# A change to a kernel

A Trainium2 kernel in Tile for eight cores. Each change is traced through the code before it is run; then its result is given, and at the end why.

## The inputs

From the reference program:

~~~python
kernel_name = 'mk_decoder_preln_d1_seqx_r4_babcd8'
~~~

The reference program's inputs, by name, type and shape, before any split over the cores:

~~~text
x: bfloat16 [2, 1024, 256]
ctx_768: bfloat16 [2, 77, 192]
L0_attn_Wq: bfloat16 [256, 256]
L0_attn_Wk: bfloat16 [256, 256]
L0_attn_Wv: bfloat16 [256, 256]
L0_attn_Wo: bfloat16 [256, 256]
L0_attn_pek: bfloat16 [513, 16]
L0_attn_pev: bfloat16 [513, 16]
L0_xattn_Wq: bfloat16 [256, 1024]
L0_xattn_Wk: bfloat16 [192, 1024]
L0_xattn_Wv: bfloat16 [192, 1024]
L0_xattn_Wo: bfloat16 [1024, 256]
L0_xattn_bo: bfloat16 [256]
L0_ffn_wg: bfloat16 [256, 8]
L0_ffn_W: bfloat16 [8, 256, 256]
L0_ffn_b: bfloat16 [8, 256]
~~~

## The kernel

This version passes the check below. Parts that the changes do not touch are left out, as marked.

~~~python
import contextlib
import concourse.bass as bass
import concourse.tile as tile
from concourse import mybir
from concourse.bass import AP
BF = mybir.dt.bfloat16
F32 = mybir.dt.float32
U32 = mybir.dt.uint32
ALU = mybir.AluOpType
ACTF = mybir.ActivationFunctionType
AX = mybir.AxisListType
NEG = -1.0e30
def input_shard_spec():
    return {
        "x": ("core_a", None, None),
        "ctx_768": ("core_a", None, None),
    }
def sap(t, off, dims):
    return AP(t.tensor, t.offset + off, [list(t.ap[0])] + [list(d) for d in dims])
def raw(t):
    return t.tensor if hasattr(t, "tensor") else t
def kernel(tc, ins, outs):
# ... lines 23 to 26 left out
    D = 256
    groups = [list(range(8))]
    with contextlib.ExitStack() as es:
        cst = es.enter_context(tc.tile_pool(name="cst", bufs=1))
        wrk = es.enter_context(tc.tile_pool(name="wrk", bufs=2))
        drm = es.enter_context(tc.tile_pool(name="drm", bufs=1, space=bass.MemoryType.DRAM))
        psA = es.enter_context(tc.tile_pool(name="psA", bufs=1, space=bass.MemoryType.PSUM))
        rot = {"S": 0, "T": 0, "D": 0, "L": 0}
        held = set()
        def turn(k, n):
            v = rot[k]
            while k == "S" and v in held:
                v = (v + 1) % n
            rot[k] = (v + 1) % n
            return v
        def bank(b, dt=F32):
            return psA.tile([128, 512 if dt is F32 else 1024], dt, tag="b%d%s" % (b, "f" if dt is F32 else "h"),
                            name="bk%d" % b, offset=2048 * b)
        def two(s):
            return psA.tile([128, 1024], F32, tag="two%d" % s, name="two%d" % s, offset=4096 * s)
        def ps2():
            return two(turn("S", 3))
        def pair(hold=False):
            s = turn("S", 3)
            if hold:
                held.add(s)
            return bank(2 * s), bank(2 * s + 1)
        def pst():
            return bank(6 + turn("T", 2), BF)
        def pst32():
            return bank(6 + turn("T", 2))
        def pd():
            return two(turn("D", 2))
        spare = [4, 5, 6, 7]
        def pl32():
            return bank(spare[turn("L", len(spare))])
        def plb():
            return bank(spare[turn("L", len(spare))], BF)
        ET = mybir.EngineType
# ... lines 66 to 68 left out
        att_cm = tc.tile_pool(name="att", bufs=1)
# ... lines 70 to 72 left out
        def load(name, shp, src, eng=None):
            t = cst.tile(shp, BF, name=name)
            return t, (eng or nc.sync).dma_start(out=t[:], in_=src)
        pek = ins["L0_attn_pek"]
        pev = ins["L0_attn_pev"]
        x_own = cst.tile([128, 2, D], BF, name="x_own")
        def load_own(a, eng, jj):
            eng.dma_start(out=x_own[:, a, :], in_=AP(raw(x), (jj * 16 + 512 * a) * D, [[64 * D, 8], [D, 16], [1, D]]))
# ... lines 81 to 83 left out
        x_all = cst.tile([128, 8, D], BF, name="x_all")
        xflat = x[0, :, :]
        def load_x(hf):
            nc.sync.dma_start(out=x_all[:, 4 * hf:4 * hf + 4, :],
                              in_=xflat[512 * hf:512 * hf + 512, :].rearrange("(t p) d -> p t d", p=128))
        load_x(0)
        load_x(1)
        PK = drm.tile([400, 16], BF, name="PK")
        nc.sync.dma_start(out=PK[0:63, :], in_=AP(raw(pek), 0, [[0, 63], [1, 16]]))
        nc.sync.dma_start(out=PK[63:391, :], in_=pek[0:328, :])
        wqT = cst.tile([128, 2, D], BF, name="wqT")
        nc.sync.dma_start_transpose(out=wqT[:], in_=ins["L0_attn_Wq"][:, :])
        wkT = cst.tile([128, 2, D], BF, name="wkT")
        nc.sync.dma_start_transpose(out=wkT[:], in_=ins["L0_attn_Wk"][:, :])
        T2 = cst.tile([128, 384], BF, name="T2")
# ... lines 99 to 101 left out
        pev0h, _ = load("pev0h", [128, 1], AP(raw(pev), 0, [[0, 8], [1, 16], [1, 1]]))
        def sel(out, base, pattern, mult, op, fill=0.0):
            nc.gpsimd.affine_select(out=out, in_=out, compare_op=op, fill=fill, base=base, pattern=pattern,
                                    channel_multiplier=mult)
        Qbd = att.tile([128, 2, 16, 16, 8], BF, name="Qbd")
        Qrl = att.tile([128, 2, 2, 16, 8, 8], BF, name="Qrl")
        def mm2(out, lhsT, rhs, start, stop=True):
            for z in range(2):
                nc.tensor.matmul(out=out[64 * z:64 * z + 64], lhsT=lhsT[:, 64 * z:64 * z + 64], rhs=rhs, start=start,
                                 stop=stop, skip_group_check=True)
        def mm1(out, lhsT, rhs, start, stop=True):
            nc.tensor.matmul(out=out, lhsT=lhsT, rhs=rhs, start=start, stop=stop, skip_group_check=True)
        def tr2(out, in_):
            for z in range(2):
                nc.tensor.transpose(out=out[64 * z:64 * z + 64], in_=in_[:, 64 * z:64 * z + 64], identity=ident[:])
        idX = cst.tile([128, 8, 8, 16], BF, name="idX")
        warm = cst.tile([128, 512], BF, name="warm")
        nc.vector.memset(warm[:], 0.0)
        ident = cst.tile([128, 128], BF, name="ident")
# ... lines 121 to 126 left out
        e16 = cst.tile([128, 16], F32, name="e16")
        nc.vector.reduce_sum(out=e16[:], in_=sap(ident, 0, [[1, 16], [16, 8]]), axis=AX.X)
        f8 = cst.tile([128, 8], F32, name="f8")
        nc.vector.reduce_sum(out=f8[:], in_=sap(ident, 0, [[16, 8], [1, 16]]), axis=AX.X)
        bmask = cst.tile([128, 8], BF, name="bmask")
        nc.gpsimd.memset(bmask[:], 1.0)
        mstrip = cst.tile([128, 112], BF, name="mstrip")
# ... lines 134 to 137 left out
        cmask = cst.tile([128, 64], BF, name="cmask")
        nc.gpsimd.tensor_copy(out=cmask[:], in_=mstrip[:, bass.ds(48 - 16 * jj_p, 64)])
        pek0c = cst.tile([128, 1], F32, name="pek0c")
        pek0f = cst.tile([128, 1], F32, name="pek0f")
        nc.gpsimd.tensor_copy(out=pek0f[:], in_=pek0h[:])
        nc.gpsimd.tensor_scalar(out=pek0c[:], in0=pek0f[:], scalar1=0.25, scalar2=None, op0=ALU.mult)
        rm3 = cst.tile([128, 8, 16], F32, name="rm3")
        nc.gpsimd.memset(rm3[:], 1.0)
        sel(rm3[:], 0, [[-1, 8], [-8, 16]], 1, ALU.is_equal)
        rmask = cst.tile([128, 8], F32, name="rmask")
        rowsel = cst.tile([128, 16], BF, name="rowsel")
# ... lines 149 to 151 left out
        zt = cst.tile([128, 16], BF, name="zt")
        nc.gpsimd.memset(zt[:], 0.0)
        DV = drm.tile([512, 16], BF, name="DV")
        nc.gpsimd.dma_start(out=DV[0:128, :], in_=zt[:])
        nc.gpsimd.dma_start(out=DV[384:512, :], in_=zt[:])
        dpev = cst.tile([128, 2, 16], BF, name="dpev")
        Tp = cst.tile([128, 2, 320], BF, name="Tp")
        k2 = cst.tile([128, 8, 154], BF, name="k2")
        woC = cst.tile([128, 4, 256], BF, name="woC")
        eps = cst.tile([128, 1], F32, name="eps")
        nc.vector.memset(eps[:], 1e-5)
        wps = ps2()
        def keep_warm(n):
            for k in range(8 * n):
                nc.tensor.matmul(out=wps[:, 0:64], lhsT=warm[:, 0:128], rhs=warm[:, 0:64], start=True, stop=True)
# ... lines 167 to 169 left out
        NP = 6
        ring = [att.tile([128, 1024], BF, name="P%d" % k) for k in range(NP)]
        Pb = []
        for t, (hh, i) in enumerate(seq):
            n, nb = 64 * (i + 1), (i + 2) // 2
            if T0 <= t < T1 and (hh == 0 or i % 2):
                P = ring[t % NP]
            else:
                P = att.tile([128, nb * 128], BF, name="Q%d" % t)
# ... lines 179 to 181 left out
        def ln_sum(xin, t):
            s6 = wrk.tile([128, 6], F32, tag="bnst", name="bnst", bufs=4)
            nc.vector.bn_stats(out=s6[:], in_=xin[:, t, :])
            return s6
        def ln_var(s6, t, mv):
            nc.vector.bn_aggr(out=mv[:, t, :], in_=s6[:])
        def ln_stat(xin, t, mv):
            ln_var(ln_sum(xin, t), t, mv)
        def ln_rstd(t0, t1, mv, rstd):
            lnv = wrk.tile([128, 8], F32, tag="lnv", name="lnv")
            nc.scalar.activation(out=lnv[:, t0:t1], in_=mv[:, t0:t1, 1], func=ACTF.Ln, bias=eps[:])
            nc.scalar.activation(out=rstd[:, t0:t1], in_=lnv[:, t0:t1], func=ACTF.Exp, scale=-0.5)
        def ln_apply(o, i, mean, rstd):
            nc.vector.tensor_scalar(out=o, in0=i, scalar1=mean, scalar2=rstd, op0=ALU.subtract, op1=ALU.mult)
        def transpose_x(xn, t0, m, xT, ev):
            p = pst()
            for ic in range(2):
                for t in range(m):
                    nc.tensor.transpose(out=p[:, (ic * m + t) * 128:(ic * m + t + 1) * 128],
                                        in_=xn[:, t0 + t, ic * 128:(ic + 1) * 128], identity=ident[:])
            ev(out=xT[:, :, t0 * 128:(t0 + m) * 128],
               in_=p[:, 0:2 * m * 128].rearrange("p (c t) -> p c t", c=2))
        mvo = cst.tile([128, 2, 2], F32, name="mvo")
        rso = cst.tile([128, 2], F32, name="rso")
        xo = cst.tile([128, 2, D], BF, name="xo")
        mva = cst.tile([128, 8, 2], F32, name="mva")
        rsa = cst.tile([128, 8], F32, name="rsa")
        nma = cst.tile([128, 8], F32, name="nma")
        xa = cst.tile([128, 8, D], BF, name="xa")
        xaT = cst.tile([128, 2, 1024], BF, name="xaT")
        xoT = cst.tile([128, 2, 256], BF, name="xoT")
        qT = cst.tile([128, 2, 256], BF, name="qT")
        kT = cst.tile([128, 2, 1024], BF, name="kT")
        def hot(p, n):
            for _ in range(n):
                nc.tensor.matmul(out=p[:, 0:512], lhsT=warm[:, 0:128], rhs=warm[:], start=True, stop=True)
        def transpose_g(t0):
            p = pst()
            for ic in range(2):
                for t in range(2):
                    tr2(p[:, (ic * 2 + t) * 128:(ic * 2 + t + 1) * 128], xa[:, t0 + t, ic * 128:(ic + 1) * 128])
            nc.scalar.copy(out=xaT[:, :, t0 * 128:(t0 + 2) * 128],
                           in_=p[:, 0:512].rearrange("p (c t) -> p c t", c=2))
            yield
        def apply_x(t, act=False):
            if act:
                nc.scalar.activation(out=xa[:, t, :], in_=x_all[:, t, :], func=ACTF.Identity,
                                     bias=nma[:, t:t + 1], scale=rsa[:, t:t + 1])
            else:
                ln_apply(xa[:, t, :], x_all[:, t, :], mva[:, t, 0:1], rsa[:, t:t + 1])
        def negmean_x(t0, t1):
            n = t1 - t0
            nc.vector.scalar_tensor_tensor(out=nma[:, t0:t0 + n], in0=mva[:, t0:t0 + n, 0], scalar=-1.0,
                                           in1=rsa[:, t0:t0 + n], op0=ALU.mult, op1=ALU.mult)
        def keys(hh, k0, k1, heat=0):
            pk = pst32()
            hot(pk, heat)
            for ic in range(2):
                mm2(pk[:, 0:k1 - k0], wkT[:, ic, hh * 128:(hh + 1) * 128], xaT[:, ic, k0:k1], ic == 0, ic == 1)
            yield
            nc.scalar.activation(out=kT[:, hh, k0:k1], in_=pk[:, 0:k1 - k0], func=ACTF.Identity, bias=pek0c[:], scale=0.25)
        def q_block(hh, i0, i1, eng):
            eng.tensor_tensor(out=Qbd[:, hh, i0:i1].rearrange("p i r h -> p (i r) h"),
                              in0=sap(qT, hh * 256 + i0 * 16, [[1, 16 * (i1 - i0)], [0, 8]]),
                              in1=sap(bmask, 0, [[0, 16 * (i1 - i0)], [1, 8]]), op=ALU.mult)
        def q_rel(h0, ps):
            for h in range(h0, h0 + 4):
                mm2(ps[:, (h - h0) * 256:(h - h0 + 1) * 256], idX[:, h].rearrange("p a b -> p (a b)"), qT[:, 0, :], True)
        def q_mask(h0, i0, i1):
            n = i1 - i0
            for rho in range(2):
                nc.vector.tensor_tensor(out=Qrl[:, rho, 0, i0:i1, :, h0:h0 + 4],
                                        in0=sap(qr[h0 // 4], i0 * 16 + rho * 8, [[16, n], [1, 8], [256, 4]]),
                                        in1=sap(bmask, 7, [[0, n], [-1, 8], [0, 4]]), op=ALU.mult)
# ... lines 256 to 289 left out
        nc.scalar.copy(out=qT[:].rearrange("p a b -> p (a b)"), in_=pq[:])
# ... lines 291 to 321 left out
        PT = att.tile([128, 9 * 16, 128], BF, name="PT")
        Ls = [cst.tile([128, 16], F32, name="Ls%d" % hh) for hh in range(2)]
        rsb = cst.tile([128, 16, 4, 16], BF, name="rsb")
        csb = cst.tile([128, 2, 2, 256], BF, name="csb")
        vsb = cst.tile([128, 8 * 256 + 32], BF, name="vsb")
        gbuf = cst.tile([128, 6 * 256 + 32], BF, name="gbuf")
        st = {}
        def pt_at(hh, kb, i):
            return (kb * 16 + i if hh == 0 else (8 - kb) * 16 + 15 - i) * 128
        def half():
            if "half" in st:
                return st.pop("half")
            s = turn("S", 3)
            st["half"] = 2 * s + 1
            return 2 * s
        def scores(t, heat=0):
            hh, i = seq[t]
            n = 64 * (i + 1)
            if n <= 512:
                b = half()
                S = bank(b)
            else:
                b = None
                S = ps2()
# ... lines 346 to 364 left out
        def rowmax(t):
            hh, i = seq[t]
            n = 64 * (i + 1)
            nm = wrk.tile([128, 1], F32, tag="nm", name="nm", bufs=4)
            nc.vector.tensor_reduce(out=nm[:], in_=st[t][:, 0:n], axis=AX.X, op=ALU.max, negate=True)
            st[t] = (st[t], nm)
        def expo(t):
            hh, i = seq[t]
            n = 64 * (i + 1)
            S, nm = st[t]
            P = Pb[t]
            nc.scalar.activation(out=P[:, 0:n], in_=S[:, 0:n], func=ACTF.Exp, bias=nm[:],
                                 accum_out=Ls[hh][:, i:i + 1])
            st[t] = P
        def transp(t):
            hh, i = seq[t]
            nb = (i + 2) // 2
            P = st[t]
            if T0 <= t < T1:
                nc.sync.dma_start_transpose(
                    out=sap(PT, pt_at(hh, 0, i), [[(1 - 2 * hh) * 2048, nb], [1, 128]]), in_=P[:, 0:nb * 128])
                return
            tp = bank(st["bank", t], BF) if t >= 30 else pst()
            for kb in range(nb):
                if t >= 28:
                    nc.tensor.transpose(out=tp[:, kb * 128:(kb + 1) * 128], in_=P[:, kb * 128:(kb + 1) * 128],
                                        identity=ident[:])
                else:
                    tr2(tp[:, kb * 128:(kb + 1) * 128], P[:, kb * 128:(kb + 1) * 128])
            st[t] = tp
        def evac(t):
            hh, i = seq[t]
            nb = (i + 2) // 2
            if T0 <= t < T1:
                return
            tp = st.pop(t)
            nc.vector.tensor_copy(out=sap(PT, pt_at(hh, 0, i), [[(1 - 2 * hh) * 2048, nb], [1, 128]]),
               in_=tp[:, 0:nb * 128].rearrange("p (b q) -> p b q", q=128))
        sg = {}
        def content(hh, CR, g, kbs, first, lo=0, hi=16, base=None):
            base = g * 256 if base is None else base
            for kb in kbs:
                i0 = max(2 * kb, lo)
                for c in range(4):
                    h1 = g * 4 + c
                    h = hh * 8 + h1
                    nc.tensor.matmul(out=CR[32 * c:32 * c + 32, base + 16 * i0:base + 16 * hi],
                                     lhsT=vsb[:, kb * 256 + h * 16:kb * 256 + h * 16 + 32],
                                     rhs=sap(PT, pt_at(hh, kb, i0) + h1, [[(1 - 2 * hh) * 128, hi - i0], [8, 16]]),
                                     start=(first and kb == kbs[0]), stop=True, skip_group_check=True)
# ... lines 415 to 431 left out
        def rt_view(t, o, m):
            return t[:, o:o + 64 * m].rearrange("p (a m s h) -> p a m s h", a=4, m=m, s=2)
        zs = [cst.tile([128, 1024], F32, name="zs%d" % hh) for hh in range(2)]
        rL = [cst.tile([128, 16], F32, name="rL%d" % hh) for hh in range(2)]
        dC = [cst.tile([128, 16, 16], BF, name="dC%d" % hh) for hh in range(2)]
        dR = [cst.tile([128, 16, 8], BF, name="dR%d" % hh) for hh in range(2)]
        def inv_l(hh, lo, hi):
            nc.vector.reciprocal(out=rL[hh][:, lo:hi], in_=Ls[hh][:, lo:hi])
        def diag_l(hh, lo, hi, eng):
            n = hi - lo
            eng.tensor_tensor(out=dC[hh][:, lo:hi, :], in0=sap(rL[hh], lo, [[1, n], [0, 16]]),
                              in1=sap(rowsel, 0, [[0, n], [1, 16]]), op=ALU.mult)
            eng.tensor_tensor(out=dR[hh][:, lo:hi, :], in0=sap(rL[hh], lo, [[1, n], [0, 8]]),
                              in1=sap(rmask, 0, [[0, n], [1, 8]]), op=ALU.mult)
        def norm_c(hh, Z, lo, hi, mm=mm2):
            for g in range(2):
                mm(Z[:, g * 256 + lo * 16:g * 256 + hi * 16],
                    sg["selC"][:, 4 * g:4 * g + 4, :].rearrange("p a b -> p (a b)"),
                    dC[hh][:, lo:hi].rearrange("p a b -> p (a b)"), True)
        def norm_r(hh, Z, lo, hi, mm=mm2):
            for r4 in range(4):
                mm(Z[:, r4 * 128 + lo * 8:r4 * 128 + hi * 8],
                    sg["selR"][:, 4 * r4:4 * r4 + 4, :].rearrange("p a b -> p (a b)"),
                    dR[hh][:, lo:hi].rearrange("p a b -> p (a b)"), True)
        def zcols(t, o, lo, hi):
            return sap(t, o + lo * 16, [[256, 2], [1, (hi - lo) * 16]])
        def zrows(t, o, lo, hi):
            return sap(t, o + lo * 8, [[128, 4], [1, (hi - lo) * 8]])
        def finish_con(hh, C, co, cs, lo, hi):
            nc.vector.tensor_tensor(out=csb[:, hh, :, lo * 16:hi * 16], in0=sap(C, co, [[cs, 2], [1, (hi - lo) * 16]]),
                                    in1=zcols(zs[hh], 0, lo, hi), op=ALU.mult)
        def finish_rel(hh, R, ro, rs, lo, hi, h0=0, h1=8):
            n = hi - lo
            nc.vector.tensor_tensor(out=sap(rsb, hh * 512 + h0 * 64 + lo, [[16, 4], [1, n], [64, h1 - h0]]),
                                    in0=sap(R, ro + h0, [[rs, 4], [8, n], [1, h1 - h0]]),
                                    in1=sap(zs[hh], 512 + lo * 8 + h0, [[128, 4], [8, n], [1, h1 - h0]]), op=ALU.mult)
        def finish_values(hh, C, co, cs, R, ro, rs, lo, hi):
            finish_con(hh, C, co, cs, lo, hi)
            finish_rel(hh, R, ro, rs, lo, hi)
        def values0():
# ... lines 472 to 475 left out
            Z = pst32()
# ... lines 477 to 480 left out
            Z = pst32()
# ... lines 482 to 485 left out
            CC, CR = pst32(), pst32()
# ... lines 487 to 500 left out
        def values_in(k0):
            pv = pst32()
            for kb in range(2):
                for ic in range(2):
                    mm2(pv[:, kb * 256:(kb + 1) * 256], xaT[:, ic, (k0 + kb) * 128:(k0 + kb + 1) * 128],
                        W["wvT"][:, ic, :], ic == 0, ic == 1)
            yield
            (nc.scalar.copy, nc.vector.tensor_copy)[k0 // 2 % 2](out=vsb[:, k0 * 256:(k0 + 2) * 256], in_=pv[:])
        QR1 = wrk.tile([128, 8, 256], BF, tag="QR1", name="QR1", bufs=1)
        def rel_half1(h0):
            ps = pst32()
            for h in range(h0, h0 + 2):
                mm2(ps[:, (h - h0) * 256:(h - h0 + 1) * 256], idX[:, h].rearrange("p a b -> p (a b)"), qT[:, 1, :], True)
            yield
            (nc.scalar.copy, nc.vector.tensor_copy)[h0 // 2 % 2](out=QR1[:, h0:h0 + 2, :].rearrange("p a b -> p (a b)"), in_=ps[:])
        def rel_mask1():
            for i4 in range(12, -1, -4):
                q_block(1, i4, i4 + 4, nc.gpsimd)
                for rho in range(2):
                    nc.gpsimd.tensor_tensor(out=Qrl[:, rho, 1, i4:i4 + 4],
                                            in0=sap(QR1, i4 * 16 + rho * 8, [[16, 4], [1, 8], [256, 8]]),
                                            in1=sap(bmask, 7, [[0, 4], [-1, 8], [0, 8]]), op=ALU.mult)
        W = {}
        wfT = cst.tile([128, 2, 8, 256], BF, name="wfT")
        WD = drm.tile([256, 256], BF, name="WD")
        def late_loads():
            for nm in ("wv", "wo"):
                W[nm + "T"] = cst.tile([128, 2, D], BF, name=nm + "T")
# ... lines 529 to 533 left out
            W["ctx_n"] = cst.tile([77, 192], BF, name="ctx_n")
            nc.sync.dma_start(out=W["ctx_n"][:], in_=ctx[0, :, :])
            for nm in ("L0_xattn_Wk", "L0_xattn_Wv"):
                yield
                t = cst.tile([128, 2, 1024], BF, name=nm)
# ... lines 539 to 541 left out
        def late_loads2():
            W["wq2"], _ = load("wq2", [128, 2, 1024], ins["L0_xattn_Wq"].rearrange("(c p) o -> p c o", p=128))
            W["wg"], _ = load("wg", [128, 2, 8], ins["L0_ffn_wg"].rearrange("(c p) e -> p c e", p=128))
            W["bff"], _ = load("bff", [8, 256], ins["L0_ffn_b"][:, :])
            bo = ins["L0_xattn_bo"]
            W["bo_b"], _ = load("bo_b", [128, 256], AP(raw(bo), 0, [[0, 128], [1, 256]]))
            W["wo2"], _ = load("wo2", [128, 8, 256], ins["L0_xattn_Wo"].rearrange("(c p) f -> p c f", p=128))
        def tables():
            selR = cst.tile([128, 16, 32], BF, name="selR")
            nc.gpsimd.tensor_copy(out=selR[:], in_=sap(rowsel, 0, [[1, 16], [0, 32]]))
            selC = cst.tile([128, 8, 32], BF, name="selC")
            nc.gpsimd.tensor_copy(out=selC[:], in_=sap(rmask, 0, [[1, 8], [0, 32]]))
            sg.update(rowsel=rowsel, selR=selR, selC=selC)
            nc.gpsimd.memset(gbuf[:, 1536:1568], 0.0)
            nc.gpsimd.dma_start(out=gbuf[:, 0:1536].rearrange("p (w e) -> p w e", w=6),
                                in_=AP(DV.tensor, DV.offset + (768 - 256 * jj_p), [[16, 128], [1024, 6], [1, 256]]))
        def wo_tables():
            for c in range(4):
                nc.sync.dma_start(out=woC[32 * c:32 * c + 16, :, :],
                                  in_=AP(WD.tensor, WD.offset + c * 16 * 256, [[256, 16], [64 * 256, 4], [1, 256]]))
                nc.sync.dma_start(out=woR[32 * c:32 * c + 16, :, :],
                                  in_=AP(WD.tensor, WD.offset, [[256, 16], [16 * 256, 16], [1, 256]]))
        def ctx_tables():
            ctx_n = W["ctx_n"]
            tp = pst()
            ctxT = cst.tile([128, 2, 77], BF, name="ctxT")
            W.update(ctxT=ctxT)
            nc.tensor.transpose(out=tp[:, 0:77], in_=ctx_n[:, 0:128], identity=ident[0:77, 0:77])
            nc.tensor.transpose(out=tp[0:64, 128:205], in_=ctx_n[:, 128:192], identity=ident[0:77, 0:77])
            yield
            nc.scalar.copy(out=ctxT[:, 0, :], in_=tp[:, 0:77])
            nc.scalar.copy(out=ctxT[0:64, 1, :], in_=tp[0:64, 128:205])
        def ctx_keys(p0, b=None):
            ctxT, wk2 = W["ctxT"], W["L0_xattn_Wk"]
            pk = pst32() if b is None else bank(b)
            for pr in range(p0, p0 + 2):
                o = (pr - p0) * 128
                mm2(pk[:, o:o + 77], wk2[:, 0, pr * 128:(pr + 1) * 128], ctxT[:, 0, :], True, False)
                mm2(pk[:, o:o + 77], wk2[0:64, 1, pr * 128:(pr + 1) * 128], ctxT[0:64, 1, :], False)
            yield
            pkv = pk[:].rearrange("p (a b) -> p a b", b=128)
            for e in range(2):
                nc.scalar.mul(out=k2[64 * e:64 * e + 64, p0:p0 + 2, 77 * e:77 * e + 77],
                              in_=pkv[64 * e:64 * e + 64, 0:2, 0:77], mul=0.125)
        v2 = cst.tile([77, 16, 65], BF, name="v2")
        nc.gpsimd.memset(v2[:, :, 64:65], 1.0)
        def ctx_values(nn, b=None, ev=nc.scalar.copy):
            ctxT, wv2 = W["ctxT"], W["L0_xattn_Wv"]
            pv = pst32() if b is None else bank(b)
            nc.tensor.matmul(out=pv[0:77, :], lhsT=ctxT[:, 0, :], rhs=wv2[:, 0, nn * 512:(nn + 1) * 512],
                             start=True, stop=False)
            nc.tensor.matmul(out=pv[0:77, :], lhsT=ctxT[0:64, 1, :], rhs=wv2[0:64, 1, nn * 512:(nn + 1) * 512],
                             start=False, stop=True)
            yield
            ev(out=v2[:, nn * 8:nn * 8 + 8, 0:64], in_=pv[0:77, :].rearrange("p (h d) -> p h d", d=64))
        def order_tables():
            myk = cst.tile([128, 8, 16], F32, name="myk")
# ... lines 599 to 601 left out
            kp = cst.tile([128, 1], F32, name="kp")
            kdiv = cst.tile([128, 8], F32, name="kdiv")
            nc.gpsimd.iota(kdiv[:], pattern=[[48, 8]], base=0, channel_multiplier=1,
                           allow_small_or_imprecise_dtypes=True)
            kdm = cst.tile([128, 8], F32, name="kdm")
# ... lines 607 to 611 left out
            ktab = cst.tile([128, 8, 8], F32, name="ktab")
# ... lines 613 to 616 left out
            kk = cst.tile([128, 8], F32, name="kk")
            nc.gpsimd.tensor_copy(out=kk[:], in_=ktab[:].rearrange("p c k -> p (c k)")[:, bass.ds(8 * pid_p, 8)])
            nc.gpsimd.tensor_scalar(out=kk[:], in0=kk[:], scalar1=kp[:], scalar2=None, op0=ALU.add)
            bef = cst.tile([128, 8, 128], BF, name="bef")
# ... lines 621 to 625 left out
            b8 = cst.tile([128, 8], F32, name="b8")
            nc.gpsimd.memset(b8[:], 0.0)
            nc.gpsimd.memset(b8[:, 4:8], 1.0)
            b1 = cst.tile([128, 1], F32, name="b1")
            nc.gpsimd.tensor_copy(out=b1[:], in_=b8[:, bass.ds(pid_p, 1)])
            B1 = cst.tile([128, 128], BF, name="B1")
            nc.gpsimd.tensor_copy(out=B1[:], in_=sap(b1, 0, [[0, 128]]))
            ones = cst.tile([128, 128], BF, name="ones")
            nc.gpsimd.memset(ones[:], 1.0)
            iota8 = cst.tile([128, 8], U32, name="iota8")
# ... lines 636 to 638 left out
            Pm = cst.tile([128, 4, 2, 128], BF, name="Pm")
# ... lines 640 to 647 left out
        def woR_zero():
            nc.gpsimd.memset(woR[:].bitcast(U32), 0)
        woR = cst.tile([128, 16, 256], BF, name="woR")
        CR1 = None
        Z1 = None
        def values1(t):
            nonlocal CR1, Z1
            if t == 28:
                CR1 = pair(True)
            if t == 29:
                inv_l(1, 4, 16)
                diag_l(1, 4, 16, nc.gpsimd)
            if t == 30 or t == 31:
                content(1, CR1[0], t - 30, [2, 3, 4, 5, 6, 7], t == 30)
# ... lines 662 to 681 left out
        def rmasks():
            nc.vector.reduce_sum(out=rmask[:], in_=rm3[:], axis=AX.X)
        def once(f, *a):
            f(*a)
            return iter(())
        def step():
            active[:] = [g for g in active if next(g, "end") != "end"]
        active = [late_loads()]
        step()
# ... lines 691 to 696 left out
        for t in range(33):
# ... lines 698 to 702 left out
                expo(t)
            step()
            if t == 32:
                transp(31)
                Z1 = pair(True)
                inv_l(1, 0, 4)
                diag_l(1, 0, 4, nc.vector)
                norm_c(1, Z1[0], 0, 16, mm1)
                norm_r(1, Z1[1], 0, 16, mm1)
                evac(31)
                nc.scalar.copy(out=zs[1][:, 0:512], in_=Z1[0][:])
                nc.scalar.copy(out=zs[1][:, 512:1024], in_=Z1[1][:])
            elif t == 31:
                transp(30)
                evac(30)
            elif t >= 26:
                transp(t - 2)
                evac(t - 2)
                if t == 30:
                    transp(29)
                    evac(29)
            elif 0 < t < 25:
                transp(t - 1)
                evac(t - 1)
            active += [f() for f in fill.get(t, ())]
            step()
            values1(t)
        while active:
            step()
        acc1 = [pst32(), pst32()]
        def wo_bias(a):
            for ic in range(2):
                nc.tensor.matmul(out=acc1[a][:, 0:256], lhsT=sap(pev0h, 0, [[0, 128]]),
                                 rhs=W["woT"][:, ic, :], start=False, stop=True, skip_group_check=True)
        def wo_con(a):
            for hg in range(4):
                nc.tensor.matmul(out=acc1[a][:, 0:256], lhsT=csb[:, hg // 2, hg % 2, a * 128:(a + 1) * 128],
                                 rhs=woC[:, hg, :], start=(hg == 0), stop=True, skip_group_check=True)
        for g in range(2):
            content(1, CR1[0], g, [0, 1], False)
        for r4 in range(4):
            relat(1, rt_view(CR1[1], 0, 8), r4, 0, 8, r4 == 0)
# ... lines 745 to 749 left out
        def wo_rel():
            for h0 in range(8):
                for h in (h0, h0 + 8):
                    hh = h // 8
                    for c in range(4):
                        nc.tensor.matmul(out=yr[c][64 * hh:64 * hh + 64, 0:256],
                                         lhsT=rsb[32 * c:32 * c + 32, h].rearrange("p a b -> p (a b)"),
                                         rhs=woR[32 * c:32 * c + 32, h, :],
                                         start=(h0 == 0), stop=True, skip_group_check=True)
        wo_con(0)
        wo_bias(0)
        wo_rel()
        wo_con(1)
        ysb = [cst.tile([128, 256], BF, name="ysb%d" % c) for c in range(4)]
        for c in range(4):
            (nc.vector.tensor_copy, nc.scalar.copy)[c % 2](out=ysb[c][:], in_=yr[c][:, 0:256])
        late_g = []
        x1 = cst.tile([128, 2, 256], F32, name="x1")
        mv2 = cst.tile([128, 2, 2], F32, name="mv2")
        rs2 = cst.tile([128, 2], F32, name="rs2")
        xn2 = cst.tile([128, 2, 256], BF, name="xn2")
        xn2T = [cst.tile([128, 2, 128], BF, name="xn2T%d" % a) for a in range(2)]
        for a in range(2):
            if a:
                wo_bias(1)
            for c in range(4):
                nc.tensor.matmul(out=acc1[a][:, 0:256], lhsT=W["Pm"][:, c, a, :],
                                 rhs=ysb[c][:], start=False, stop=True, skip_group_check=True)
        late_g.append(ctx_keys(4, 2))
        next(late_g[-1])
        late_g.append(ctx_keys(6, 3))
        next(late_g[-1])
        late_g.append(ctx_values(1, 1, nc.vector.tensor_copy))
        next(late_g[-1])
        def x1_add(a):
            nc.vector.tensor_tensor(out=x1[:, a, :], in0=x_own[:, a, :], in1=acc1[a][:, 0:256], op=ALU.add)
        x1_add(0)
        b0 = ln_sum(x1, 0)
        ln_var(b0, 0, mv2)
        x1_add(1)
        ln_rstd(0, 1, mv2, rs2)
        next(late_g[0], None)
        b1 = ln_sum(x1, 1)
        ln_apply(xn2[:, 0, :], x1[:, 0, :], mv2[:, 0, 0:1], rs2[:, 0:1])
        ln_var(b1, 1, mv2)
        ln_rstd(1, 2, mv2, rs2)
        pool_order.__exit__(None, None, None)
        att_cm.__exit__(None, None, None)
        late = es.enter_context(tc.tile_pool(name="late", bufs=1, reuse_waits="tile"))
        def ln_T(xn, xnT, a, b, ev):
            p = bank(b, BF)
            for ic in range(2):
                nc.tensor.transpose(out=p[:, ic * 128:(ic + 1) * 128], in_=xn[:, a, ic * 128:(ic + 1) * 128],
                                    identity=ident[:])
            ev(out=xnT[a][:].rearrange("p c t -> p (c t)"), in_=p[:, 0:256])
        q2 = [late.tile([128, 8, 128], BF, name="q2_%d" % a) for a in range(2)]
        def x_q(a, o0, b, ev):
            p = bank(b)
            for oc in range(4):
                for ic in range(2):
                    nc.tensor.matmul(out=p[:, oc * 128:(oc + 1) * 128],
                                     lhsT=W["wq2"][:, ic, (o0 + oc) * 128:(o0 + oc + 1) * 128],
                                     rhs=xn2T[a][:, ic, :], start=(ic == 0), stop=(ic == 1))
            qp[a, o0] = p
            if ev:
                x_qev(a, o0, ev)
        qp = {}
        def x_qev(a, o0, ev):
            ev(out=q2[a][:, o0:o0 + 4, :].rearrange("p a b -> p (a b)"), in_=qp[a, o0][:])
        x1b = late.tile([128, 2, 256], F32, name="x1b")
        nc.gpsimd.tensor_tensor(out=x1b[:], in0=x1[:], in1=sap(W["bo_b"], 0, [[0, 2], [1, 256]]), op=ALU.add)
        nm2 = [[late.tile([128, 128], BF, name="nm2%d%d" % (a, h)) for h in range(2)] for a in range(2)]
        for a in range(2):
            for h in range(2):
                nc.gpsimd.memset(nm2[a][h][:].bitcast(U32), 0)
        nmT = [[late.tile([128, 128], BF, name="nmT%d%d" % (a, h)) for h in range(2)] for a in range(2)]
        p2T = [[late.tile([77, 8, 128], BF, name="p2T%d%d" % (a, h)) for h in range(2)] for a in range(2)]
        a2 = [late.tile([128, 16, 64], BF, name="a2_%d" % a) for a in range(2)]
        a2T = [late.tile([128, 8, 128], BF, name="a2T%d" % a) for a in range(2)]
        rden = late.tile([128, 2, 16], F32, name="rden")
        x2 = late.tile([128, 2, 256], F32, name="x2")
        def x_max(a, half, b2):
            p = two(b2)
            for k in range(4):
                o = (k // 2) * 512 + (k % 2) * 154
                nc.tensor.matmul(out=p[:, o:o + 154], lhsT=q2[a][:, 4 * half + k, :], rhs=k2[:, 4 * half + k, :],
                                 start=True, stop=True)
            nc.vector.tensor_reduce(out=nm2[a][half][:, 0:8].rearrange("p (x y) -> p x y", x=2),
                                    in_=sap(p, 0, [[512, 2], [77, 4], [1, 77]]), axis=AX.X, op=ALU.max, negate=True)
        def x_maxT(a, half, b, ev):
            tp = bank(b, BF)
            nc.tensor.transpose(out=tp[:, 0:128], in_=nm2[a][half][:], identity=ident[:])
            ev(out=nmT[a][half][:], in_=tp[:, 0:128])
        def xcol(h1):
            return (h1 % 2) * 512 + (h1 // 2) * 128
        def x_qk(a, half, b2, heat=0):
            ps = two(b2)
            hot(ps, heat)
            for h1 in range(8):
                h = half * 8 + h1
                e = h % 2
                nc.tensor.matmul(out=ps[0:77, xcol(h1):xcol(h1) + 128],
                                 lhsT=k2[64 * e:64 * e + 64, h // 2, 77 * e:77 * e + 77],
                                 rhs=q2[a][64 * e:64 * e + 64, h // 2, :], start=(h1 < 2), stop=True,
                                 skip_group_check=True)
            return ps
        def x_exp(a, half, ps):
            for h1 in range(8):
                h = half * 8 + h1
                nc.tensor.matmul(out=ps[0:77, xcol(h1):xcol(h1) + 128], lhsT=sap(ident, h1, [[0, 77]]),
                                 rhs=nmT[a][half][:], start=False, stop=True, skip_group_check=True)
            nc.scalar.activation(out=p2T[a][half][:].rearrange("p (h e) q -> p e h q", e=2),
                                 in_=ps[0:77, :].rearrange("p (e h q) -> p e h q", e=2, h=4), func=ACTF.Exp)
        def x_av(a, h0, h1, b, heat=0):
            p = bank(b)
            hot(p, heat)
            for h in range(h0, h1):
                nc.tensor.matmul(out=p[:, (h - h0) * 65:(h - h0 + 1) * 65], lhsT=p2T[a][h // 8][:, h % 8, :],
                                 rhs=v2[:, h, :], start=True, stop=True)
            yield
            n = h1 - h0
            pv = p[:, 0:n * 65].rearrange("p (h d) -> p h d", d=65)
            nc.vector.reciprocal(out=rden[:, a, h0:h1], in_=pv[:, :, 64])
            nc.vector.tensor_tensor(out=a2[a][:, h0:h1, :], in0=pv[:, :, 0:64],
                                    in1=sap(rden, a * 16 + h0, [[1, n], [0, 64]]), op=ALU.mult)
        def x_aT(a, p0, p1, b, ev):
            p = bank(b, BF)
            for pr in range(p0, p1):
                nc.tensor.transpose(out=p[:, (pr - p0) * 128:(pr - p0 + 1) * 128],
                                    in_=a2[a][:, 2 * pr:2 * pr + 2, :].rearrange("p h d -> p (h d)"), identity=ident[:])
            yield
            ev(out=a2T[a][:, p0:p1, :].rearrange("p a b -> p (a b)"), in_=p[:, 0:(p1 - p0) * 128])
        def x_out(a, b, heat=0):
            p = bank(b)
            hot(p, heat)
            for pr in range(8):
                nc.tensor.matmul(out=p[:, 0:256], lhsT=a2T[a][:, pr, :], rhs=W["wo2"][:, pr, :],
                                 start=(pr == 0), stop=(pr == 7))
            yield
            nc.vector.tensor_tensor(out=x2[:, a, :], in0=x1b[:, a, :], in1=p[:, 0:256], op=ALU.add)
        mv3 = cst.tile([128, 2, 2], F32, name="mv3")
        rs3 = cst.tile([128, 2], F32, name="rs3")
        xn3 = cst.tile([128, 2, 256], BF, name="xn3")
        xn3T = [cst.tile([128, 2, 128], BF, name="xn3T%d" % a) for a in range(2)]
        oh = cst.tile([128, 2, 8], BF, name="oh")
        ohf = [cst.tile([128, 8], F32, name="ohf%d" % a) for a in range(2)]
        lg = {}
        gate = cst.tile([128, 2], F32, name="gate")
        mx = [cst.tile([128, 8], F32, name="mx%d" % a) for a in range(2)]
        ix = [cst.tile([128, 8], U32, name="ix%d" % a) for a in range(2)]
        def moe_logits(a, b):
            plg = lg[a] = bank(b)
            for ic in range(2):
                nc.tensor.matmul(out=plg[:, 0:8], lhsT=xn3T[a][:, ic, :], rhs=W["wg"][:, ic, :],
                                 start=(ic == 0), stop=(ic == 1))
        def moe_top(a):
            nc.vector.max(out=mx[a][:], in_=lg[a][:, 0:8])
            nc.vector.max_index(out=ix[a][:], in_max=mx[a][:], in_values=lg[a][:, 0:8])
            for o in (oh[:, a, :], ohf[a][:]):
                nc.vector.tensor_tensor(out=o, in0=W["iota8"][:], in1=sap(ix[a], 0, [[0, 8]]), op=ALU.is_equal)
        def moe_gate(a):
            nmx = wrk.tile([128, 1], F32, tag="nmx", name="nmx")
            ex = wrk.tile([128, 8], F32, tag="ex", name="ex")
            sm = wrk.tile([128, 1], F32, tag="sm", name="sm")
            nc.vector.tensor_scalar(out=nmx[:], in0=mx[a][:, 0:1], scalar1=-1.0, scalar2=None, op0=ALU.mult)
            nc.scalar.activation(out=ex[:], in_=lg[a][:, 0:8], func=ACTF.Exp, bias=nmx[:], accum_out=sm[:])
            nc.vector.reciprocal(out=gate[:, a:a + 1], in_=sm[:])
        ys = [[late.tile([128, 2, 256], BF, name="ys%d%d" % (a, e)) for e in range(4)] for a in range(2)]
        fp = {}
        def moe_ffn(a, e2, b):
            p = fp[a, e2] = bank(b)
            for ic in range(2):
                nc.tensor.matmul(out=p[:], lhsT=xn3T[a][:, ic, :],
                                 rhs=wfT[:, ic, 2 * e2:2 * e2 + 2, :].rearrange("p a b -> p (a b)"),
                                 start=(ic == 0), stop=(ic == 1))
        def moe_take(a, e2, on_act):
            p = fp.pop((a, e2))
            if on_act:
                for e in range(2):
                    nc.scalar.mul(out=ys[a][e2][:, e, :], in_=p[:, e * 256:(e + 1) * 256],
                                  mul=ohf[a][:, 2 * e2 + e:2 * e2 + e + 1])
            else:
                nc.vector.tensor_tensor(out=ys[a][e2][:], in0=p[:].rearrange("p (e f) -> p e f", e=2),
                                        in1=sap(ohf[a], 2 * e2, [[1, 2], [0, 256]]), op=ALU.mult)
        vcopy, acopy = nc.vector.tensor_copy, nc.scalar.copy
        def end(*gs):
            for g in gs:
                next(g, None)
        def begin(g):
            next(g)
            return g
        ln_T(xn2, xn2T, 0, 4, acopy)
        ln_apply(xn2[:, 1, :], x1[:, 1, :], mv2[:, 1, 0:1], rs2[:, 1:2])
        end(late_g[1])
        x_q(0, 0, 6, acopy)
        end(late_g[2])
        ln_T(xn2, xn2T, 1, 5, vcopy)
        x_q(0, 4, 7, acopy)
        x_max(0, 0, 1)
        x_q(1, 0, 4, acopy)
        x_max(0, 1, 0)
        x_q(1, 4, 5, None)
        x_maxT(0, 0, 4, acopy)
        x_qev(1, 4, acopy)
        s00 = x_qk(0, 0, 1)
        x_max(1, 0, 3)
        x_maxT(0, 1, 4, acopy)
        x_exp(0, 0, s00)
        x_max(1, 1, 2)
        s01 = x_qk(0, 1, 0)
        x_exp(0, 1, s01)
        v0 = begin(x_av(0, 0, 6, 2))
        x_maxT(1, 0, 6, vcopy)
        x_maxT(1, 1, 7, vcopy)
        end(v0)
        s10 = x_qk(1, 0, 2)
        x_exp(1, 0, s10)
        v0 = begin(x_av(0, 6, 12, 3))
        s11 = x_qk(1, 1, 3)
        x_exp(1, 1, s11)
        end(v0)
        end(begin(x_av(0, 12, 16, 0)))
        end(begin(x_aT(0, 0, 6, 1, acopy)))
        hot(bank(2), 1)
        v0 = begin(x_av(1, 0, 6, 2))
        t1 = begin(x_aT(0, 6, 8, 3, acopy))
        end(v0)
        end(t1)
        v0 = begin(x_av(1, 6, 12, 4))
        v1 = begin(x_av(1, 12, 16, 5))
        o0 = begin(x_out(0, 0))
        end(v0)
        end(begin(x_aT(1, 0, 3, 6, acopy)))
        end(v1)
        end(begin(x_aT(1, 3, 6, 1, acopy)))
        end(o0)
        t1 = begin(x_aT(1, 6, 8, 7, vcopy))
        b0 = ln_sum(x2, 0)
        end(t1)
        ln_var(b0, 0, mv3)
        o1 = begin(x_out(1, 3))
        ln_rstd(0, 1, mv3, rs3)
        hot(bank(2), 1)
        ln_apply(xn3[:, 0, :], x2[:, 0, :], mv3[:, 0, 0:1], rs3[:, 0:1])
        ln_T(xn3, xn3T, 0, 0, acopy)
        hot(bank(2), 2)
        end(o1)
        b1 = ln_sum(x2, 1)
        moe_logits(0, 1)
        ln_var(b1, 1, mv3)
        moe_ffn(0, 0, 4)
        moe_top(0)
        ln_rstd(1, 2, mv3, rs3)
        moe_ffn(0, 1, 5)
        moe_take(0, 0, True)
        ln_apply(xn3[:, 1, :], x2[:, 1, :], mv3[:, 1, 0:1], rs3[:, 1:2])
        ln_T(xn3, xn3T, 1, 6, vcopy)
        moe_gate(0)
        moe_ffn(0, 2, 0)
        moe_logits(1, 7)
        moe_top(1)
        ohall = cst.tile([128, 8, 16], BF, name="ohall")
# ... lines 1012 to 1016 left out
        gT = cst.tile([8, 2, 128], BF, name="gT")
        accs = [bank(6), bank(7)]
        def moe_sum(a):
            acc = accs[a]
            nc.tensor.matmul(out=acc[:, 0:256], lhsT=gT[:, a, :], rhs=W["bff"][:], start=True, stop=False)
            for e in range(8):
                nc.tensor.matmul(out=acc[:, 0:256], lhsT=ident[:], rhs=ys[a][e // 2][:, e % 2, :], start=False,
                                 stop=(e == 7))
        moe_ffn(0, 3, 2)
        moe_take(0, 1, False)
        moe_take(0, 2, True)
        moe_gate(1)
        moe_take(0, 3, False)
        moe_ffn(1, 0, 3)
        moe_ffn(1, 1, 1)
        moe_take(1, 0, True)
        tp = bank(6, BF)
        for a in range(2):
            nc.tensor.transpose(out=tp[0:8, a * 128:(a + 1) * 128], in_=oh[:, a, :], identity=ident[:])
        nc.scalar.copy(out=gT[:].rearrange("p a b -> p (a b)"), in_=tp[0:8, 0:256])
# ... lines 1037 to 1042 left out
        bef, B1, ones = W["bef"], W["B1"], W["ones"]
# ... lines 1044 to 1055 left out
        lt = cst.tile([128, 2, 8], F32, name="lt")
        ls = cst.tile([128, 2], F32, name="ls")
        keep = cst.tile([128, 2], F32, name="keep")
        ob = [late.tile([128, 256], BF, name="ob%d" % a) for a in range(2)]
# ... lines 1060 to 1067 left out
        every = late.tile([128, 4096], BF, name="every")
# ... lines 1069 to 1082 left out
~~~

## The check

Each version is built for the chip and then run in the instruction-level simulator with its race detector on. The run must end, and the outputs must be finite and agree with the reference within bounds. A version can fail by a data race, a semaphore race, a deadlock, NaN or inf, wrong values, a read of memory that it has not written, or a refusal by the build. The simulator fills memory that was never written with NaN and refuses most reads of bytes that still belong to an earlier tile. Tile gives a tile its slot at its first write; tiles of one tag take their slots in the order in which the code first writes them, while other ready work may be reordered; a deadlock over slots is found when the kernel is built.

## Change 1, to the kernel above

~~~diff
--- before.py
+++ after.py
@@ -191,6 +191,12 @@
             lnv = wrk.tile([128, 8], F32, tag="lnv", name="lnv")
             nc.scalar.activation(out=lnv[:, t0:t1], in_=mv[:, t0:t1, 1], func=ACTF.Ln, bias=eps[:])
             nc.scalar.activation(out=rstd[:, t0:t1], in_=lnv[:, t0:t1], func=ACTF.Exp, scale=-0.5)
+        nhalf = cst.tile([128, 1], F32, name="nhalf")
+        nc.gpsimd.memset(nhalf[:], -0.5)
+        def ln_rstd_pool(t0, t1, mv, rstd):
+            ve = wrk.tile([128, 8], F32, tag="ve", name="ve")
+            nc.gpsimd.tensor_scalar(out=ve[:, t0:t1], in0=mv[:, t0:t1, 1], scalar1=1e-5, scalar2=None, op0=ALU.add)
+            nc.gpsimd.tensor_tensor(out=rstd[:, t0:t1], in0=ve[:, t0:t1], in1=nhalf[:], op=ALU.pow)
         def ln_apply(o, i, mean, rstd):
             nc.vector.tensor_scalar(out=o, in0=i, scalar1=mean, scalar2=rstd, op0=ALU.subtract, op1=ALU.mult)
         def transpose_x(xn, t0, m, xT, ev):
@@ -703,18 +709,18 @@
                 expo(t)
             step()
             if t == 32:
-                transp(31)
                 Z1 = pair(True)
-                inv_l(1, 0, 4)
-                diag_l(1, 0, 4, nc.vector)
                 norm_c(1, Z1[0], 0, 16, mm1)
                 norm_r(1, Z1[1], 0, 16, mm1)
-                evac(31)
                 nc.scalar.copy(out=zs[1][:, 0:512], in_=Z1[0][:])
                 nc.scalar.copy(out=zs[1][:, 512:1024], in_=Z1[1][:])
             elif t == 31:
                 transp(30)
                 evac(30)
+                transp(31)
+                inv_l(1, 0, 4)
+                diag_l(1, 0, 4, nc.vector)
+                evac(31)
             elif t >= 26:
                 transp(t - 2)
                 evac(t - 2)
@@ -729,15 +735,19 @@
             values1(t)
         while active:
             step()
-        acc1 = [pst32(), pst32()]
+        acc = bank(7)
+        acc1 = [acc[:, 0:256], acc[:, 256:512]]
+        for a in range(2):
+            nc.tensor.matmul(out=acc1[a], lhsT=ident[:], rhs=x_own[:, a, :], start=(a == 0), stop=True,
+                             skip_group_check=True)
         def wo_bias(a):
             for ic in range(2):
-                nc.tensor.matmul(out=acc1[a][:, 0:256], lhsT=sap(pev0h, 0, [[0, 128]]),
+                nc.tensor.matmul(out=acc1[a], lhsT=sap(pev0h, 0, [[0, 128]]),
                                  rhs=W["woT"][:, ic, :], start=False, stop=True, skip_group_check=True)
         def wo_con(a):
             for hg in range(4):
-                nc.tensor.matmul(out=acc1[a][:, 0:256], lhsT=csb[:, hg // 2, hg % 2, a * 128:(a + 1) * 128],
-                                 rhs=woC[:, hg, :], start=(hg == 0), stop=True, skip_group_check=True)
+                nc.tensor.matmul(out=acc1[a], lhsT=csb[:, hg // 2, hg % 2, a * 128:(a + 1) * 128],
+                                 rhs=woC[:, hg, :], start=False, stop=True, skip_group_check=True)
         for g in range(2):
             content(1, CR1[0], g, [0, 1], False)
         for r4 in range(4):
@@ -764,7 +774,6 @@
         for c in range(4):
             (nc.vector.tensor_copy, nc.scalar.copy)[c % 2](out=ysb[c][:], in_=yr[c][:, 0:256])
         late_g = []
-        x1 = cst.tile([128, 2, 256], F32, name="x1")
         mv2 = cst.tile([128, 2, 2], F32, name="mv2")
         rs2 = cst.tile([128, 2], F32, name="rs2")
         xn2 = cst.tile([128, 2, 256], BF, name="xn2")
@@ -773,7 +782,7 @@
             if a:
                 wo_bias(1)
             for c in range(4):
-                nc.tensor.matmul(out=acc1[a][:, 0:256], lhsT=W["Pm"][:, c, a, :],
+                nc.tensor.matmul(out=acc1[a], lhsT=W["Pm"][:, c, a, :],
                                  rhs=ysb[c][:], start=False, stop=True, skip_group_check=True)
         late_g.append(ctx_keys(4, 2))
         next(late_g[-1])
@@ -781,18 +790,15 @@
         next(late_g[-1])
         late_g.append(ctx_values(1, 1, nc.vector.tensor_copy))
         next(late_g[-1])
-        def x1_add(a):
-            nc.vector.tensor_tensor(out=x1[:, a, :], in0=x_own[:, a, :], in1=acc1[a][:, 0:256], op=ALU.add)
-        x1_add(0)
+        x1 = acc[:].rearrange("p (a d) -> p a d", a=2)
         b0 = ln_sum(x1, 0)
         ln_var(b0, 0, mv2)
-        x1_add(1)
-        ln_rstd(0, 1, mv2, rs2)
+        ln_rstd_pool(0, 1, mv2, rs2)
+        b1 = ln_sum(x1, 1)
+        ln_var(b1, 1, mv2)
+        ln_rstd_pool(1, 2, mv2, rs2)
+        ln_apply(xn2[:, 0, :], x1[:, 0, :], mv2[:, 0, 0:1], rs2[:, 0:1])
         next(late_g[0], None)
-        b1 = ln_sum(x1, 1)
-        ln_apply(xn2[:, 0, :], x1[:, 0, :], mv2[:, 0, 0:1], rs2[:, 0:1])
-        ln_var(b1, 1, mv2)
-        ln_rstd(1, 2, mv2, rs2)
         pool_order.__exit__(None, None, None)
         att_cm.__exit__(None, None, None)
         late = es.enter_context(tc.tile_pool(name="late", bufs=1, reuse_waits="tile"))
@@ -816,8 +822,6 @@
         qp = {}
         def x_qev(a, o0, ev):
             ev(out=q2[a][:, o0:o0 + 4, :].rearrange("p a b -> p (a b)"), in_=qp[a, o0][:])
-        x1b = late.tile([128, 2, 256], F32, name="x1b")
-        nc.gpsimd.tensor_tensor(out=x1b[:], in0=x1[:], in1=sap(W["bo_b"], 0, [[0, 2], [1, 256]]), op=ALU.add)
         nm2 = [[late.tile([128, 128], BF, name="nm2%d%d" % (a, h)) for h in range(2)] for a in range(2)]
         for a in range(2):
             for h in range(2):
@@ -836,8 +840,8 @@
                                  start=True, stop=True)
             nc.vector.tensor_reduce(out=nm2[a][half][:, 0:8].rearrange("p (x y) -> p x y", x=2),
                                     in_=sap(p, 0, [[512, 2], [77, 4], [1, 77]]), axis=AX.X, op=ALU.max, negate=True)
-        def x_maxT(a, half, b, ev):
-            tp = bank(b, BF)
+        def x_maxT(a, half, b, ev, o=0):
+            tp = bank(b, BF)[:, o:]
             nc.tensor.transpose(out=tp[:, 0:128], in_=nm2[a][half][:], identity=ident[:])
             ev(out=nmT[a][half][:], in_=tp[:, 0:128])
         def xcol(h1):
@@ -880,13 +884,13 @@
             yield
             ev(out=a2T[a][:, p0:p1, :].rearrange("p a b -> p (a b)"), in_=p[:, 0:(p1 - p0) * 128])
         def x_out(a, b, heat=0):
-            p = bank(b)
-            hot(p, heat)
+            p = acc1[a]
+            nc.tensor.matmul(out=p, lhsT=W["ones"][0:1, :], rhs=W["bo_b"][0:1, :], start=False, stop=True,
+                             skip_group_check=True)
             for pr in range(8):
-                nc.tensor.matmul(out=p[:, 0:256], lhsT=a2T[a][:, pr, :], rhs=W["wo2"][:, pr, :],
-                                 start=(pr == 0), stop=(pr == 7))
-            yield
-            nc.vector.tensor_tensor(out=x2[:, a, :], in0=x1b[:, a, :], in1=p[:, 0:256], op=ALU.add)
+                nc.tensor.matmul(out=p, lhsT=a2T[a][:, pr, :], rhs=W["wo2"][:, pr, :], start=False, stop=True,
+                                 skip_group_check=True)
+            yield
         mv3 = cst.tile([128, 2, 2], F32, name="mv3")
         rs3 = cst.tile([128, 2], F32, name="rs3")
         xn3 = cst.tile([128, 2, 256], BF, name="xn3")
@@ -944,38 +948,38 @@
         x_q(0, 0, 6, acopy)
         end(late_g[2])
         ln_T(xn2, xn2T, 1, 5, vcopy)
-        x_q(0, 4, 7, acopy)
+        x_q(0, 4, 0, acopy)
         x_max(0, 0, 1)
         x_q(1, 0, 4, acopy)
         x_max(0, 1, 0)
         x_q(1, 4, 5, None)
-        x_maxT(0, 0, 4, acopy)
+        x_maxT(0, 0, 6, acopy)
         x_qev(1, 4, acopy)
         s00 = x_qk(0, 0, 1)
-        x_max(1, 0, 3)
-        x_maxT(0, 1, 4, acopy)
+        x_max(1, 0, 2)
+        x_maxT(0, 1, 6, acopy, 128)
         x_exp(0, 0, s00)
         x_max(1, 1, 2)
         s01 = x_qk(0, 1, 0)
         x_exp(0, 1, s01)
         v0 = begin(x_av(0, 0, 6, 2))
-        x_maxT(1, 0, 6, vcopy)
-        x_maxT(1, 1, 7, vcopy)
+        x_maxT(1, 0, 6, vcopy, 256)
+        x_maxT(1, 1, 6, vcopy, 384)
         end(v0)
         s10 = x_qk(1, 0, 2)
         x_exp(1, 0, s10)
         v0 = begin(x_av(0, 6, 12, 3))
-        s11 = x_qk(1, 1, 3)
+        s11 = x_qk(1, 1, 0)
         x_exp(1, 1, s11)
         end(v0)
-        end(begin(x_av(0, 12, 16, 0)))
-        end(begin(x_aT(0, 0, 6, 1, acopy)))
-        hot(bank(2), 1)
-        v0 = begin(x_av(1, 0, 6, 2))
+        end(begin(x_av(0, 12, 16, 6)))
+        end(begin(x_aT(0, 0, 6, 2, acopy)))
+        hot(bank(3), 1)
+        v0 = begin(x_av(1, 0, 6, 4))
         t1 = begin(x_aT(0, 6, 8, 3, acopy))
         end(v0)
         end(t1)
-        v0 = begin(x_av(1, 6, 12, 4))
+        v0 = begin(x_av(1, 6, 12, 0))
         v1 = begin(x_av(1, 12, 16, 5))
         o0 = begin(x_out(0, 0))
         end(v0)
@@ -983,26 +987,27 @@
         end(v1)
         end(begin(x_aT(1, 3, 6, 1, acopy)))
         end(o0)
-        t1 = begin(x_aT(1, 6, 8, 7, vcopy))
-        b0 = ln_sum(x2, 0)
+        t1 = begin(x_aT(1, 6, 8, 2, vcopy))
+        b0 = ln_sum(x1, 0)
         end(t1)
         ln_var(b0, 0, mv3)
         o1 = begin(x_out(1, 3))
-        ln_rstd(0, 1, mv3, rs3)
+        ln_rstd_pool(0, 1, mv3, rs3)
         hot(bank(2), 1)
-        ln_apply(xn3[:, 0, :], x2[:, 0, :], mv3[:, 0, 0:1], rs3[:, 0:1])
+        ln_apply(xn3[:, 0, :], x1[:, 0, :], mv3[:, 0, 0:1], rs3[:, 0:1])
         ln_T(xn3, xn3T, 0, 0, acopy)
         hot(bank(2), 2)
         end(o1)
-        b1 = ln_sum(x2, 1)
+        b1 = ln_sum(x1, 1)
+        nc.scalar.copy(out=x2[:].rearrange("p a d -> p (a d)"), in_=acc[:])
         moe_logits(0, 1)
         ln_var(b1, 1, mv3)
         moe_ffn(0, 0, 4)
         moe_top(0)
-        ln_rstd(1, 2, mv3, rs3)
+        ln_rstd_pool(1, 2, mv3, rs3)
         moe_ffn(0, 1, 5)
         moe_take(0, 0, True)
-        ln_apply(xn3[:, 1, :], x2[:, 1, :], mv3[:, 1, 0:1], rs3[:, 1:2])
+        ln_apply(xn3[:, 1, :], x1[:, 1, :], mv3[:, 1, 0:1], rs3[:, 1:2])
         ln_T(xn3, xn3T, 1, 6, vcopy)
         moe_gate(0)
         moe_ffn(0, 2, 0)
~~~

### Trace

1. The hunks in order.
 - a: new `nhalf` [128,1] F32 in `cst`, filled on GpSimd. `ln_rstd_pool` uses a new `wrk` tag "ve", with GpSimd add and pow.
 - b: `transp(31)`, `inv_l(1,0,4)`, `diag_l` and `evac(31)` move from t=32 to t=31.
 - c: `acc1` becomes the two 256-column halves of one `bank(7)` tile, seeded by ident times `x_own`. `wo_con` loses its start flag.
 - d: SBUF `x1` and `x1_add` go. `x1` is a view of `acc`, and both rstd calls move to GpSimd.
 - e: `x1b` is removed.
 - f: `x_maxT` gets a column offset.
 - g: `x_out` accumulates into `acc1[a]`, with a K=1 bias matmul.
 - h: banks are renumbered from `x_q(0, 4, ...)` to `x_aT(1, 6, 8, ...)`.
 - i: the third norm reads `x1`, and ScalarE copies `acc` to `x2`.

2. Hunk a. `in0=mv[:, t0:t1, 1]` is [128,1] for calls (0,1) and (1,2), so `nhalf[:]` matches the shape. All operands are SBUF F32, which GpSimd can reach. `ve[:, t0:t1]` is written before pow reads it, and `nhalf` is written by its memset. The formula (var + 1e-5)^-0.5 equals the old exp(-0.5 ln(var + eps)). Does GpSimd accept `ALU.pow` in a tensor_tensor? The Trainium skill does not say, so a small refusal risk remains. Pool-to-Pool dependencies through `ve` need a semaphore, and Tile generates all of them.

3. Hunk b. Does `transp(31)` at t=31 have its P? The printed `expo(t)` stands before the branch and ends with `st[t] = P`, so at t=31 st[31] is the exponent tile. `inv_l(1,0,4)` reads `Ls[1][:, 0:4]`, whose columns come from the expo calls up to 31. `norm_c` and `norm_r` at t=32 read `dC` and `dR` columns 0..16: 4..16 come from t=29 and 0..4 now from t=31. All are written earlier.

4. Bank of `transp(31)`: `bank(st["bank", t], BF)`. The assignment lies in left-out lines. If another tile held that bank at t=31 and was emptied only by a later emission, the slot would matter. `transp(30)` has the same form and already runs at t=31, and the score tile of 31 is consumed by expo(31) before. The left-out lines do not allow a full closure; no fault shows. `Z1 = pair(True)` still takes its turn at t=32, and `transp(31)` takes no turn since t >= 30 bypasses `pst()`. The "S" rotation is therefore unchanged.

5. Hunk c, rotation: two `pst32()` calls are dropped from "T", which has period 2, so the parity afterwards is the same.
 The first write of `acc` is now before the last `content(1, CR1[0], g, [0, 1], False)`. Bank 7's earlier tenants are the `pst`/`pst32` tiles; the `while active` loop has drained every generator, so their evacuations are emitted. `yr` is allocated in left-out lines. The old code kept one `pst32` bank live from `wo_con(0)` across `wo_rel`, and wrote the other at `wo_con(1)` before the `ysb` copies. Nothing printed places `yr` in bank 7.

6. Hunk c, written bits. The a=0 seed has `start=True`: it clears bits over the whole 2 KiB bank on all four quadrants and writes columns 0-255. The a=1 seed has start False, finds bits clear in columns 256-511, and overwrites. This is the single-`first_mm` idiom with disjoint columns that the Trainium skill's PSUM page gives for two groups sharing a bank. Then `wo_con`, `wo_bias` and the Pm matmuls all have start False and add.
 Could the a=1 seed overtake the a=0 seed and have its bits cleared? Both seeds need only `ident`, `x_own` and the slot, which are ready long before; a=0 is traced first, and two TensorE instructions on one bank of one tile get queue order from Tile, which leaves it first. If the order did flip, a=1's first later matmul would overwrite the residual. No printed operand makes a=0 later than a=1.

7. Values: ident.T @ x_own equals x_own exactly in fp32, so `acc` equals the old `x1`. Dropping start from `wo_con` is right because the seed is already there.

8. Hunk d. `acc[:].rearrange("p (a d) -> p a d", a=2)` is [128,2,256]. bn_stats and tensor_scalar have one PSUM tensor input each, and mean and rstd are SBUF pointer scalars: legal. GpSimd touches `mv2` and `rs2`, never `acc`. The GpSimd consumer of SBUF `x1`, the `x1b` addition, is removed too, so no GpSimd PSUM read arises.

9. Hunk g. `W["ones"]` is used later in unchanged code as `W["ones"]`; `W["Pm"]`, also built in `order_tables`, is consumed before `x_out`. The exact update is left out. `ones` is a BF [128,128] tile set to 1.0, so [0:1,:] gives K=1, M=128, and `bo_b[0:1,:]` gives 256 columns: the bias reaches every row once. Is K=1 followed by K=128 in one bank a row-tile conflict? The hazard is between different row tiles running concurrently; the K=128 matmul covers row group 0 as well, so it is not a disjoint tile.
 Accumulation order: bits in both halves are set, so bias and eight products add to x1, giving old `x1b + p`. The `yield` remains, so `begin(x_out(...))` works.

10. Reads against overwrites of `acc`. `ln_apply(xn2[:, 0, :])` and `ln_apply(xn2[:, 1, :])` both come before `x_out(0, 0)`. After it come `ln_sum(x1, 0)`, then `x_out(1, 3)`, which writes columns 256-511, then `ln_apply(xn3[:, 0, :])`, which reads 0-255. PE write against DVE read on one bank would be a collision; Tile's bank tracking serializes two engines on one bank of a tensor, and here both go through the one tile `acc`. The ScalarE copy beside DVE's `ln_sum(x1, 1)` is the same case.

11. Does anything claim bank 7 while `acc` lives? `x_q(0,4)` goes to 0, `x_max(1,0)` to two(2)=4,5, `x_maxT` to 6, `s11` to two(0)=0,1, and `x_aT(1,6,8)` to 2. `two(3)` no longer occurs. The next bank 7 claim is `moe_logits(1, 7)`, traced after `ln_apply(xn3[:, 1, :], x1...)` and after the `x2` copy. Its release does not depend on a later instruction.

12. Hunk h, other banks by tenant.
 - Bank 0: `x_q(0,4)` copied, `x_max(0,1)` reduced, s01 exponentiated, s11 exponentiated, `x_av(1,6,12)` ended, `ln_T` of xn3, then `moe_ffn(0,2)`.
 - Banks 2,3: late_g 0 and 1 ended, `x_max(0,0)`, s00 exponentiated, then `x_av(0,0,6,2)` ended and `x_av(0,6,12,3)` ended, then `x_aT(0,0,6,2)`, hot(3), `x_aT(0,6,8,3)`, and `x_aT(1,6,8,2)` ended before the hot calls.
 - Banks 4,5: `x_qev(1, 4, acopy)` precedes `x_max(1,0,2)`; then `x_max(1,1,2)`, s10, `x_av(1,0,6,4)`, `x_av(1,12,16,5)`.
 - Bank 6: `x_q(0,0)`, four `x_maxT` tiles each copied out, `x_av(0,12,16,6)` ended, `x_aT(1,0,3,6)` ended, `ln_T` of xn3.
 - Bank 1: late_g[2] ended, s11 consumed, `x_aT(1,3,6,1)` ended, `moe_logits(0,1)`.
 Every predecessor's last read is traced before the next first write.

13. `x_maxT` offsets run to 384+128=512, inside 1024 BF columns; the copy reads what the transpose wrote. SBUF falls by two 2 KiB tiles and gains little, so space closes.

14. Weighing. No fault follows from the printed lines. The riskiest access is the shared bank 7 accumulator: the bits close by `start=(a == 0)` and the life closes by `moe_logits(1, 7)` coming after `ln_apply(xn3[:, 1, :], ...)`. Remaining doubts are pow on GpSimd, the unseen bank of `transp(31)`, and unseen `yr`. The forecast is a pass.

Verdict before the run: it passes the check (chance of passing: 77 in 100).

### Result

The version passed the check.

## Why change 1 passed

A near version deadlocked:

~~~text
concourse.bass_interp.DeadlockException: Deadlock detected!
Tile two3_1857 (needed by I-1858, InstMatmult from kernel.py::839) is waiting for a slot of tag 'two3' (without tag= or offset=, a tile's tag is its name) of pool 'psA' (bufs=1); live tiles on the bytes of that tag's free slots: bk7_1476.
If tiles on the same bytes must be live at the same time, give one of them other bytes, for example with offset= or a larger ring window.
Core 0, ins I-1859, InstMatmult from kernel.py::839 deadlocked waiting for instruction I-1858, InstMatmult from kernel.py::839 to start in instruction I-1859
[cut]
~~~

From that version to this one:

~~~diff
--- before.py
+++ after.py
@@ -954,9 +954,9 @@
         x_max(0, 1, 0)
         x_q(1, 4, 5, None)
-        x_maxT(0, 0, 4, acopy)
+        x_maxT(0, 0, 6, acopy)
         x_qev(1, 4, acopy)
         s00 = x_qk(0, 0, 1)
-        x_max(1, 0, 3)
-        x_maxT(0, 1, 4, acopy)
+        x_max(1, 0, 2)
+        x_maxT(0, 1, 6, acopy, 128)
         x_exp(0, 0, s00)
         x_max(1, 1, 2)
@@ -964,21 +964,21 @@
         x_exp(0, 1, s01)
         v0 = begin(x_av(0, 0, 6, 2))
-        x_maxT(1, 0, 6, vcopy)
-        x_maxT(1, 1, 6, vcopy, 128)
+        x_maxT(1, 0, 6, vcopy, 256)
+        x_maxT(1, 1, 6, vcopy, 384)
         end(v0)
         s10 = x_qk(1, 0, 2)
         x_exp(1, 0, s10)
         v0 = begin(x_av(0, 6, 12, 3))
-        s11 = x_qk(1, 1, 3)
+        s11 = x_qk(1, 1, 0)
         x_exp(1, 1, s11)
         end(v0)
-        end(begin(x_av(0, 12, 16, 0)))
-        end(begin(x_aT(0, 0, 6, 1, acopy)))
-        hot(bank(2), 1)
-        v0 = begin(x_av(1, 0, 6, 2))
+        end(begin(x_av(0, 12, 16, 6)))
+        end(begin(x_aT(0, 0, 6, 2, acopy)))
+        hot(bank(3), 1)
+        v0 = begin(x_av(1, 0, 6, 4))
         t1 = begin(x_aT(0, 6, 8, 3, acopy))
         end(v0)
         end(t1)
-        v0 = begin(x_av(1, 6, 12, 4))
+        v0 = begin(x_av(1, 6, 12, 0))
         v1 = begin(x_av(1, 12, 16, 5))
         o0 = begin(x_out(0, 0))
@@ -988,5 +988,5 @@
         end(begin(x_aT(1, 3, 6, 1, acopy)))
         end(o0)
-        t1 = begin(x_aT(1, 6, 8, 4, vcopy))
+        t1 = begin(x_aT(1, 6, 8, 2, vcopy))
         b0 = ln_sum(x1, 0)
         end(t1)
~~~

The change keeps the residual sum in one long-lived tile, `acc = bank(7)`, from the seed matmuls until the last reads of `x1`. The place most likely to break was any other tile over bank 7's bytes in that span. `two(s)` has `offset=4096 * s`, so `two(3)` covers banks 6 and 7.

The near version still called `x_max(1, 0, 3)` and `x_qk(1, 1, 3)`. Its message names the pair: tile `two3_1857`, needed by an `InstMatmult`, waits for a slot while `bk7_1476` is live on those bytes. That `bk7` is `acc`, the one printed tile of bank 7 still in use there. Line 839 is the matmul in `x_max`, as the line numbers of the hunk headers show, so the waiting call is `x_max(1, 0, 3)`. Later accesses of `acc`, such as `x_out(1, 3)` and `ln_sum(x1, 1)`, come after the waiting matmul in the traced program. `x_out(1, 3)` needs `a2T[1]`, which needs the maxima that `x_max(1, 0, 3)` computes, so the wait could not end.

The new lines `x_max(1, 0, 2)` and `x_qk(1, 1, 0)` move those tiles to banks 4,5 and 0,1. The remaining bank edits rearrange tenants around them, and `x_maxT` packs four transposes into bank 6 at columns 0, 128, 256 and 384. The next printed claim of bank 7, `moe_logits(1, 7)`, follows `ln_apply(xn3[:, 1, :], x1[:, 1, :], ...)`. The deciding rule, that a tile cannot take bytes of a live tile, comes from the message.

On a chip. No chip run of this version is shown, and a pass in the simulator leaves that open.

The trace in hindsight. The forecast was right, and step 11 decided it: "`two(3)` no longer occurs" holds, and it is what the near version lacked.

Step 12's list for bank 1 is incomplete: before s11 it omits `x_max(0, 1, 0)` and s01, two-bank tiles that its bank 0 list does name, and it stops before `moe_ffn(1, 1, 1)`, which claims bank 1 later. Step 12's bank 2,3 list has `x_max(0,0)` and s00 right, since `two(1)` is banks 2,3.

Steps 4, 5 and 9 rested partly on left-out lines. The pass settles that the build accepts `ALU.pow` on GpSimd and that the unseen banks of `transp(31)` and `yr` caused no failure.

To carry over. When a change keeps a PSUM accumulator alive across later phases, list every later tile whose offset range covers its bank, two-bank tiles included, and check that no access of the accumulator has to wait for the first write of such a tile, since that write waits for the accumulator's last access.
